# A change to a kernel

A Trainium2 kernel in Tile for eight cores. Each change is traced through the code before it is run; then its result is given, and at the end why.

## The inputs

From the reference program:

~~~python
kernel_name = 'mk_conv_seq_d2_conv_nchw64_1021e3'
~~~

The reference program's inputs, by name, type and shape, before any split over the cores:

~~~text
x: bfloat16 [16, 64, 64, 64]
L0_conv_conv_w1: bfloat16 [64, 64, 3, 3]
L0_conv_conv_b1: bfloat16 [64]
L0_conv_conv_w2: bfloat16 [64, 64, 3, 3]
L0_conv_conv_b2: bfloat16 [64]
L0_conv_in_proj_w: bfloat16 [64, 256]
L0_conv_conv1d_w: bfloat16 [128, 1, 4]
L0_conv_conv1d_b: bfloat16 [128]
L0_conv_x_proj_w: bfloat16 [128, 36]
L0_conv_dt_proj_w: bfloat16 [4, 128]
L0_conv_dt_proj_b: bfloat16 [128]
L0_conv_A_log: bfloat16 [128, 16]
L0_conv_D: bfloat16 [128]
L0_conv_out_proj_w: bfloat16 [128, 64]
L1_conv_w_cam: bfloat16 [64, 64]
L1_conv_w_q: bfloat16 [32, 64]
L1_conv_w_k: bfloat16 [32, 64]
L1_conv_w_v: bfloat16 [64, 64]
L1_conv_w_bn: bfloat16 [64, 128]
~~~

## The kernel

This version passes the check below.

~~~python
import concourse.bass as bass
import concourse.tile as tile
from concourse import mybir
from concourse.masks import make_identity
F32 = mybir.dt.float32
BF = mybir.dt.bfloat16
AF = mybir.ActivationFunctionType
ALU = mybir.AluOpType
AX = mybir.AxisListType
T = 1024
NCH = 4
NS = 16
def input_shard_spec():
    return {"x": (("core_a", "core_b", "hbm"), None, None, None)}
def kernel(tc, ins, outs):
    nc = tc.nc
    out = outs[0]
    with tc.sbuf_pool(name="sb", bufs=1) as sb, tc.psum_pool(name="ps", bufs=1) as ps:
        K(tc, nc, ins, out, sb, ps).run()
class Im:
    pass
class K:
    def __init__(self, tc, nc, ins, out, sb, ps):
        self.tc, self.nc, self.ins, self.out, self.sb, self.ps = tc, nc, ins, out, sb, ps
        self.pw = {k[8:]: v for k, v in ins.items() if k.startswith("L0_conv_")}
        self.aw = {k[8:]: v for k, v in ins.items() if k.startswith("L1_conv_")}
        self.n = 0
    def t(self, shape, dt, tag, bufs=1):
        self.n += 1
        return self.sb.tile(shape, dt, name=f"{tag}_{self.n}", tag=tag, bufs=bufs)
    def big(self):
        self.n += 1
        return self.ps.tile([128, 1024], F32, name=f"big_{self.n}", tag="big", bufs=2)
    def yb(self):
        self.n += 1
        return self.ps.tile([128, 1024], F32, name=f"y_{self.n}", tag="y", bufs=1)
    def mm(self, shape=(128, 512), dt=F32):
        self.n += 1
        return self.ps.tile(list(shape), dt, name=f"m_{self.n}", tag="m", bufs=1)
    def av(self):
        self.n += 1
        return self.ps.tile([128, 512], F32, name=f"av_{self.n}", tag="av", bufs=1)
    def job(self, pe, evac, eng="v", first=True):
        self.mq[0 if first else 1].append((pe, evac, eng))
    def tick(self, eng="va"):
        if self.mp is not None:
            ev, x, e = self.mp
            if e not in eng:
                return
            self.mp = None
            ev(x)
        for q in self.mq:
            if q:
                pe, ev, e = q.pop(0)
                self.mp = (ev, pe(), e)
                break
    def act(self, *a, **k):
        return self.tc.keep_in_program_order(self.nc.scalar.activation(*a, **k))
    def mul(self, *a, **k):
        return self.tc.keep_in_program_order(self.nc.tensor.matmul(*a, **k))
    def tra(self, *a, **k):
        return self.tc.keep_in_program_order(self.nc.tensor.transpose(*a, **k))
    def later(self, d, f):
        self.misc.setdefault(self.hs + d, []).append(f)
    def run_misc(self):
        for f in self.misc.pop(self.hs, []):
            f()
        self.tick()
    def run(self):
        self.misc, self.hs = {}, 0
        self.queue, self.mq, self.mp = [], ([], []), None
        self.t_dve = self.t_act = 0.0
        self.weights()
        self.conv_alloc()
        self.conv_weights(1)
        self.conv1(0, 16)
        self.conv1(16, 17)
        self.conv_weights(2)
        self.conv2(0, 16)
        self.rest_weights()
        im = [self.setup_image(0), self.setup_image(1)]
        self.pre(im[0], [0], [])
        steps = [(i, c, k) for i in range(2) for c in range(NCH) for k in range(NS // 2)]
        N = len(steps)
        def at(st, f):
            def g():
                if self.queue:
                    self.later(1, g)
                else:
                    f()
            self.misc.setdefault(2 * st, []).append(g)
        at(-2, lambda: self.conv1(17, 33))
        at(-1, lambda: self.conv2(16, 32))
        at(0, lambda: self.conv1(33, 49))
        at(1, lambda: self.conv2(32, 48))
        at(2, lambda: self.conv1(49, 64))
        at(3, lambda: self.pre(im[0], [1], [0, 1]))
        at(4, lambda: self.conv2(48, 64))
        at(6, lambda: self.pre(im[0], [2, 3], [2, 3]))
        at(9, lambda: self.pre(im[1], [0, 1], [0, 1]))
        at(13, lambda: self.pre(im[1], [2, 3], [2, 3]))
        self.S = {}
        for s in range(-3, N + 2):
            if s + 3 < N:
                i, c, k = steps[s + 3]
                self.loads(s + 3, im[i], c, k)
            if 0 <= s + 2 < N:
                self.da(s + 2)
            if 0 <= s + 1 < N:
                self.dbu(s + 1)
            for m in range(2):
                self.hs = 2 * s + m
                self.run_misc()
                if 0 <= s < N:
                    self.scan1(s, m)
                    self.fill(3.3, 1.04)
            if 0 <= s < N:
                self.hc(s)
            if 2 <= s <= N + 1:
                self.sums(s - 2)
                i, c, k = steps[s - 2]
                if k == NS // 2 - 1:
                    self.later(1, lambda i=i, c=c: self.post(im[i], c))
        while self.misc or self.queue or self.mp or any(self.mq):
            self.hs += 1
            self.run_misc()
            if self.queue:
                self.queue.pop(0)()
        self.send(im[0])
        self.send(im[1])
    def fill(self, dve, act):
        self.t_dve += dve
        self.t_act += act
        while self.queue and self.t_act + 0.9 <= self.t_dve:
            self.queue.pop(0)()
            self.t_act += 0.9
            self.tick("a")
        if not self.queue:
            self.t_act = max(self.t_act, self.t_dve)
    def weights(self):
        nc, t, pw, aw = self.nc, self.t, self.pw, self.aw
        self.xin = t([128, 64, 64], BF, "vT", 2)
        xf = self.ins["x"].rearrange("b c h w -> (b c) h w")
        for r0, r1 in ((0, 18), (18, 34), (34, 64)):
            nc.sync.dma_start(out=self.xin[:, r0:r1, :], in_=xf[:, r0:r1, :])
        self.wb, self.cw, self.cb, self.cbs = [], [], [], []
        for k in (1, 2):
            wb = t([128, 128, 9], BF, "h", 4)
            nc.vector.memset(wb[0:64, 64:128, :], 0.0)
            nc.vector.memset(wb[64:128, 0:64, :], 0.0)
            for im in range(2):
                nc.scalar.dma_start(
                    out=wb[64 * im:64 * im + 64, 64 * im:64 * im + 64, :].rearrange("p a b -> p (a b)"),
                    in_=pw[f"conv_w{k}"].rearrange("o i a b -> o (i a b)"))
            b0 = t([128, 1], BF, f"cb{k}b")
            for im in range(2):
                nc.scalar.dma_start(out=b0[64 * im:64 * im + 64, :], in_=pw[f"conv_b{k}"][:].unsqueeze(1))
            self.wb.append((wb, b0))
        idf = t([128, 128], F32, "idf")
        make_identity(nc, idf[:])
        idb = t([128, 128], BF, "idb")
        nc.vector.tensor_copy(idb[:], idf[:])
        self.idf, self.idb = idf, idb
    def conv_weights(self, k):
        nc, t = self.nc, self.t
        wb, b0 = self.wb[k - 1]
        wt = t([128, 9, 128], BF, f"cwt{k}")
        for n0, n1, tag in ((0, 5, "m"), (5, 9, "av")):
            p = self.ps.tile([128, 5, 128], BF, name=f"cwp{k}{n0}", tag=tag, bufs=1)
            for j in range(n0, n1):
                self.tra(p[:, j - n0, :], wb[:, :, j], self.idb[:])
            nc.vector.tensor_copy(wt[:, n0:n1, :], p[:, 0:n1 - n0, :])
        b1 = t([128, 1], F32, f"cb{k}f")
        nc.vector.tensor_copy(b1[:], b0[:])
        b2 = t([128, 1], F32, f"cb{k}s")
        nc.vector.tensor_scalar(b2[:], b1[:], 0.01, None, ALU.mult)
        self.cbs.append(b2)
        self.cw.append(wt)
        self.cb.append(b1)
    def rest_weights(self):
        nc, t, pw, aw = self.nc, self.t, self.pw, self.aw
        idf, idb = self.idf, self.idb
        win = t([128, 256], BF, "win")
        for im in range(2):
            nc.sync.dma_start(out=win[64 * im:64 * im + 64, :], in_=pw["in_proj_w"][:, :])
        self.win = win
        c1 = t([128, 128, 4], BF, "c1")
        nc.sync.dma_start(out=c1[:].rearrange("p d j -> p (d j)"),
                            in_=pw["conv1d_w"].rearrange("d a j -> (d a j)").unsqueeze(0).broadcast_to([128, 512]))
        wj = t([128, 4, 128], BF, "wj")
        for j in range(4):
            nc.vector.tensor_tensor(wj[:, j, :], win[:, 0:128], c1[:, :, j], ALU.mult)
        self.wj = wj
        def vec(name, key):
            b0 = t([128, 1], BF, name + "b")
            nc.sync.dma_start(out=b0[:], in_=pw[key][:].unsqueeze(1))
            b1 = t([128, 1], F32, name + "f")
            nc.vector.tensor_copy(b1[:], b0[:])
            return b1
        self.c1b = vec("c1bias", "conv1d_b")
        self.dtb = vec("dtbias", "dt_proj_b")
        Dv = vec("Dv", "D")
        self.diagD = t([128, 128], BF, "diagD")
        nc.vector.tensor_scalar(self.diagD[:], idf[:], Dv[:], None, ALU.mult)
        xp = t([128, 36], BF, "xp")
        nc.sync.dma_start(out=xp[:], in_=pw["x_proj_w"][:, :])
        self.xp = xp
        dtw = t([4, 128], BF, "dtw")
        nc.sync.dma_start(out=dtw[:], in_=pw["dt_proj_w"][:, :])
        p = self.mm((4, 128), BF)
        self.tra(p[:], xp[:, 0:4], idb[:])
        xpT = t([4, 128], BF, "xpT")
        nc.vector.tensor_copy(xpT[:], p[:])
        p = self.mm((128, 128))
        self.mul(p[:], xpT[:], dtw[:], start=True, stop=True)
        self.wdt = t([128, 128], BF, "wdt")
        nc.vector.tensor_copy(self.wdt[:], p[:])
        al = t([128, NS], BF, "al")
        alv = pw["A_log"].rearrange("(g d) n -> n d g", d=8)
        for n in range(NS):
            nc.sync.dma_start(out=al[8 * n:8 * n + 8, :], in_=alv[n])
        i8 = t([128, 8], F32, "i8")
        nc.vector.tensor_reduce(i8[:], idf[:].rearrange("p (n d) -> p d n", d=8), axis=AX.X, op=ALU.add)
        self.sel = t([128, 4, 32], BF, "sel")
        nc.vector.memset(self.sel[:], 0.0)
        for r in range(4):
            nc.vector.tensor_copy(self.sel[:, r, 8 * r:8 * r + 8], i8[:])
        alf = t([128, NS], F32, "alf")
        nc.vector.tensor_scalar(alf[:], al[:], 85.0, None, ALU.min)
        ae = t([128, NS], F32, "ae")
        self.act(ae[:], alf[:], AF.Exp)
        self.A = t([128, NS], F32, "A")
        nc.vector.tensor_scalar(self.A[:], ae[:], -1.0, None, ALU.mult)
        self.wo = t([128, 2, 64], BF, "wo")
        for im in range(2):
            nc.sync.dma_start(out=self.wo[:, im, :], in_=pw["out_proj_w"][:, :])
        wq = t([32, 64], BF, "wq")
        nc.sync.dma_start(out=wq[:], in_=aw["w_q"][:, :])
        wk = t([32, 64], BF, "wk")
        nc.sync.dma_start(out=wk[:], in_=aw["w_k"][:, :])
        p = self.mm((64, 64))
        self.mul(p[:], wq[:], wk[:], start=True, stop=True)
        self.gT = t([64, 2, 64], BF, "gT")
        nc.vector.tensor_copy(self.gT[:, 0, :], p[:])
        nc.vector.tensor_copy(self.gT[:, 1, :], p[:])
        ga = t([64, 64], F32, "gabs")
        g1 = t([64, 1], F32, "g1")
        self.act(ga[:], p[:], AF.Abs, accum_out=g1[:])
        p = self.mm((64, 64))
        self.tra(p[:], ga[:], idf[0:64, 0:64])
        g2 = t([64, 1], F32, "g2")
        nc.vector.tensor_reduce(g2[:], p[:], axis=AX.X, op=ALU.add)
        g3 = t([64, 1], F32, "g3")
        nc.vector.tensor_scalar(g3[:], g1[:], g2[:], 0.5, ALU.add, ALU.mult)
        self.gb = t([64, 128], F32, "gb")
        nc.vector.tensor_copy(self.gb[:], g3[:].to_broadcast([64, 128]))
        wc = t([64, 64], BF, "wc")
        nc.sync.dma_start(out=wc[:], in_=aw["w_cam"][:, :])
        self.wvc = t([64, 128], BF, "wvc")
        p = self.mm((64, 64), BF)
        self.tra(p[:], wc[:], idb[0:64, 0:64])
        nc.vector.tensor_copy(self.wvc[:, 64:128], p[:])
        wbn = t([64, 128], BF, "wbn")
        nc.sync.dma_start(out=wbn[:], in_=aw["w_bn"][:, :])
        p = self.mm((128, 64), BF)
        self.tra(p[:], wbn[:], idb[0:64, 0:64])
        self.wbnT = t([128, 64], BF, "wbnT")
        nc.vector.tensor_copy(self.wbnT[:], p[:])
        wv = t([128, 64], BF, "wv")
        nc.sync.dma_start(out=wv[64:128, :], in_=aw["w_v"][:, :])
        p = self.mm((64, 64))
        self.mul(p[:], wv[64:128, :], self.wbnT[64:128, :], start=True, stop=True)
        nc.vector.tensor_copy(self.wvc[:, 0:64], p[:])
    def conv_alloc(self):
        self.y1 = self.t([128, 64, 64], BF, "vT", 2)
        self.y2 = self.t([128, 64, 64], BF, "xk", 2)
    def conv1(self, r0, r1):
        self.conv(self.xin, self.y1, 0, r0, r1)
    def conv2(self, r0, r1):
        self.conv(self.y1, self.y2, 1, r0, r1)
    def conv(self, src, dst, k, row0, row1):
        nc, t = self.nc, self.t
        taps = [(1, 1)] + [(a, b) for a in range(3) for b in range(3) if (a, b) != (1, 1)]
        p = self.big()
        for r0 in range(row0, row1, 8):
            r1 = min(r0 + 8, row1)
            off = 64 * (r0 - row0)
            po = p[:, off:off + 64 * (r1 - r0)].rearrange("p (r w) -> p r w", w=64)
            for q, (dy, dx) in enumerate(taps):
                lo = max(r0, 1 - dy)
                hi = min(r1, 65 - dy)
                wl, wh = max(0, 1 - dx), min(64, 65 - dx)
                self.mul(
                    po[:, lo - r0:hi - r0, wl:wh], self.cw[k][:, dy * 3 + dx, :],
                    src[:, lo + dy - 1:hi + dy - 1, wl + dx - 1:wh + dx - 1],
                    start=(q == 0), stop=(q == 8))
        n = 64 * (row1 - row0)
        lo_ = t([128, T], F32, "da", 6)
        self.act(lo_[:, 0:n], p[:, 0:n], AF.Identity, bias=self.cbs[k][:], scale=0.01)
        nc.vector.scalar_tensor_tensor(dst[:, row0:row1, :].rearrange("p r w -> p (r w)"), p[:, 0:n],
                                       self.cb[k][:], lo_[:, 0:n], ALU.add, ALU.max)
    def setup_image(self, i):
        t = self.t
        im = Im()
        im.i = i
        im.u, im.zs, im.dr, im.acc = {}, {}, {}, {}
        im.xk = None
        im.carry = t([128, NS], BF, "carry", 2)
        im.xm = im.res = im.mc = None
        im.done = []
        return im
    def pre(self, im, us_of, zs_of):
        nc, t = self.nc, self.t
        i = im.i
        y = self.y2[64 * i:64 * i + 64].rearrange("p r w -> p (r w)")
        pt = slice(64 * i, 64 * i + 64)
        H = (slice(0, 512), slice(512, 1024))
        us = {}
        def store(name, c, src, rows):
            d = nc.dram_tensor(f"{name}_{i}_{c}", [rows, T], BF)
            nc.sync.dma_start(out=d[:, :], in_=src[:])
            im.dr.setdefault(c, {})[name] = d
        for c in us_of:
            us[c] = t([128, T], BF, "u", 2)
            p = self.big()
            for q in range(2):
                s0 = c * T + 512 * q
                for n, j in enumerate((3, 2, 1, 0)):
                    sh = 3 - j
                    lo = max(s0, sh)
                    self.mul(p[:, 512 * q + lo - s0:512 * q + 512], self.wj[pt, j, :],
                             y[:, lo - sh:s0 + 512 - sh], start=(n == 0), stop=(n == 3))
            self.act(us[c][:], p[:], AF.Silu, bias=self.c1b[:])
        for c in zs_of:
            z = t([128, T], BF, "zs", 2)
            p = self.big()
            for q in range(2):
                s0 = c * T + 512 * q
                self.mul(p[:, H[q]], self.win[pt, 128:256], y[:, s0:s0 + 512], start=True, stop=True)
            self.act(z[:], p[:], AF.Silu)
            store("zs", c, z, 128)
        chunks = us_of
        for n, c in enumerate(chunks):
            u = us[c]
            de = t([128, T], BF, "de", 2)
            p = self.big()
            for q in range(2):
                self.mul(p[:, H[q]], self.wdt[:], u[:, H[q]], start=True, stop=True)
            self.act(de[:], p[:], AF.Softplus, bias=self.dtb[:])
            store("de", c, de, 128)
            bcs = t([32, T], BF, "bcs", 2)
            p = self.big()
            for q in range(2):
                self.mul(p[0:32, H[q]], self.xp[:, 4:36], u[:, H[q]], start=True, stop=True)
            self.act(bcs[:], p[0:32, :], AF.Copy)
            store("bc", c, bcs, 32)
            du = t([128, T], BF, "du", 2)
            eng = nc.vector if c == 0 and i == 0 else nc.gpsimd
            eng.tensor_tensor(du[:], de[:], u[:], ALU.mult)
            store("du", c, du, 128)
            store("u", c, u, 128)
        self.t_act += 2.9 * len(chunks) + len(zs_of) + 3.9
    def loads(self, s, im, c, k):
        nc, t = self.nc, self.t
        o = Im()
        self.S[s] = o
        o.im, o.c, o.k = im, c, k
        dr = im.dr[c]
        de, du, bc = dr["de"], dr["du"], dr["bc"]
        if k == 0:
            im.br = t([128, T], BF, "br", 2)
            im.cr = t([128, T], BF, "cr", 2)
            nc.sync.dma_start(out=im.br[:], in_=bc[0:16, :].unsqueeze(1).broadcast_to([16, 8, T]))
            nc.sync.dma_start(out=im.cr[:], in_=bc[16:32, :].unsqueeze(1).broadcast_to([16, 8, T]))
        if k == 2:
            im.u[c] = t([128, T], BF, "ul", 2)
            nc.sync.dma_start(out=im.u[c][:], in_=dr["u"][:, :])
        if k == 7:
            im.zs[c] = t([128, T], BF, "zl", 2)
            nc.sync.dma_start(out=im.zs[c][:], in_=dr["zs"][:, :])
        o.br, o.cr = im.br, im.cr
        dev = de[:, :].rearrange("(j r d) t -> r d j t", r=4, d=8)
        duv = du[:, :].rearrange("(j r d) t -> r d j t", r=4, d=8)
        r, jj = k // 2, k % 2
        o.dl = t([128, 2, T], BF, "dl", 3)
        o.db = t([128, 2, T], BF, "db", 4)
        for tile_, view in ((o.dl, dev), (o.db, duv)):
            for m in range(2):
                nc.sync.dma_start(out=tile_[:, m, :],
                                  in_=view[r][:, 2 * jj + m, :].unsqueeze(0).broadcast_to([16, 8, T]))
    def dbu(self, s):
        o = self.S[s]
        eng = self.nc.gpsimd if s % 4 == 3 else self.nc.vector
        eng.tensor_tensor(o.db[:], o.db[:], o.br[:].unsqueeze(1).to_broadcast([128, 2, T]), ALU.mult)
    def da(self, s):
        o = self.S[s]
        o.da = []
        for m in range(2):
            g = 4 * (2 * (o.k % 2) + m) + o.k // 2
            d = self.t([128, T], F32, "da", 6)
            self.act(d[:], o.dl[:, m, :], AF.Exp, scale=self.A[:, g:g + 1])
            o.da.append(d)
    def scan1(self, s, m):
        nc = self.nc
        o = self.S[s]
        if m == 0:
            o.h = self.t([128, 2, T], BF, "h", 4)
        n = 2 * o.k + m
        init = 0.0 if o.c == 0 else o.im.carry[:, n:n + 1]
        nc.vector.tensor_tensor_scan(o.h[:, m, :], o.da[m][:], o.db[:, m, :], init, ALU.mult, ALU.add)
    def hc(self, s):
        nc = self.nc
        o = self.S[s]
        if o.c < NCH - 1:
            nc.gpsimd.tensor_copy(o.im.carry[:, 2 * o.k:2 * o.k + 2].unsqueeze(2), o.h[:, :, T - 1:T])
        nc.gpsimd.tensor_tensor(o.h[:], o.h[:], o.cr[:].unsqueeze(1).to_broadcast([128, 2, T]), ALU.mult)
    def sums(self, s):
        nc = self.nc
        o = self.S.pop(s)
        im, c = o.im, o.c
        r, jj = o.k // 2, o.k % 2
        if o.k == 0:
            im.py = self.yb()
            for q in range(2):
                self.mul(im.py[:, 512 * q:512 * q + 512], self.diagD[:], im.u[c][:, 512 * q:512 * q + 512],
                                 start=True, stop=False)
        for q in range(2):
            for m in range(2):
                j = 2 * jj + m
                self.mul(im.py[32 * j:32 * j + 32, 512 * q:512 * q + 512], self.sel[:, r, :],
                                 o.h[:, m, 512 * q:512 * q + 512], start=False, stop=(r == 3),
                                 tile_position=(0, 32 * j))
    def post(self, im, c):
        nc, t = self.nc, self.t
        sl = slice(T * c, T * c + T)
        H = (slice(0, 512), slice(512, 1024))
        eng = "a" if im.i == 0 else "v"
        yg = t([128, T], BF, "yg", 1)
        nc.vector.tensor_tensor(yg[:], im.py[:], im.zs[c][:], ALU.mult)
        x1 = t([128, T], BF, "x1", 1)
        if im.xk is None:
            im.xk = t([128, 4096], BF, "xk", 2)
            im.qp = t([128, 4096], BF, "qp", 2)
            im.vT = t([128, 32, 192], BF, "vT", 2)
            nc.gpsimd.memset(im.vT[:, :, 64:128], 1.0)
        def out_proj(q):
            def pe():
                p = self.mm()
                self.mul(p[:], self.wo[:].rearrange("p a b -> p (a b)"), yg[:, H[q]], start=True, stop=True)
                return p
            def evac(p):
                self.evac(im, x1[:, H[q]], p[:])
                if q == 1:
                    self.later(1, bound)
            self.job(pe, evac, eng)
        def bound():
            xm = t([64, 1], F32, "xm", 4)
            nc.vector.tensor_reduce(xm[:], x1[0:64, :], axis=AX.X, op=ALU.max, apply_absolute_value=True)
            if im.xm is not None:
                xn = t([64, 1], F32, "xm", 4)
                nc.vector.tensor_tensor(xn[:], xm[:], im.xm[:], ALU.max)
                xm = xn
            im.xm = xm
            x2 = t([64, 1], F32, "x2", 2)
            nc.vector.tensor_tensor(x2[:], xm[:], xm[:], ALU.mult)
            def pe():
                p = self.mm((128, 1))
                self.mul(p[:], self.gb[:], x2[:], start=True, stop=True)
                return p
            def evac(p):
                s = t([128, 1], F32, "s", 2)
                nc.vector.tensor_scalar(s[:], p[:], 30.0, None, ALU.is_le)
                im.s = s
                nc.vector.tensor_scalar(im.xk[:, sl], x1[:], s[:], None, ALU.mult)
                for q in range(2):
                    qproj(q)
                for h in range(2):
                    values(h)
            self.later(1, lambda: self.job(pe, evac))
        def qproj(q):
            def pe():
                p = self.mm()
                self.mul(p[:], self.gT[:].rearrange("p a b -> p (a b)"), x1[0:64, H[q]], start=True, stop=True)
                return p
            def evac(p):
                dst = im.qp[:, T * c + 512 * q:T * c + 512 * q + 512]
                if im.i == 0:
                    self.act(dst, p[:], AF.Copy, scale=im.s[:])
                    self.t_act += 0.5
                else:
                    nc.vector.tensor_scalar(dst, p[:], im.s[:], None, ALU.mult)
            self.job(pe, evac, eng)
        def values(h):
            m0 = 8 * c + 4 * h
            def pe():
                p = self.mm()
                for q in range(4):
                    m = m0 + q
                    self.mul(p[:, 128 * q:128 * q + 128], im.xk[0:64, 128 * m:128 * m + 128], self.wvc[:],
                             start=True, stop=True)
                return p
            def evac(p):
                dst = im.vT[:, m0:m0 + 4, :].rearrange("p a (b e) -> p a b e", b=3)[:, :, 0:3:2, :]
                self.evac(im, dst, p[:].rearrange("p (a b e) -> p a b e", a=4, b=2))
                if h == 1:
                    self.queue += self.attn_units(im, c)
                    if c == NCH - 1:
                        self.later(1, lambda: self.channel(im))
            self.job(pe, evac, eng)
        for q in range(2):
            out_proj(q)
    def evac(self, im, dst, src):
        if im.i == 0:
            self.act(dst, src, AF.Copy)
            self.t_act += 0.5
        else:
            self.nc.vector.tensor_copy(dst, src)
    def attn_units(self, im, c):
        nc, t = self.nc, self.t
        last = c == NCH - 1
        units = []
        for qb in range(2 * c + 2):
            m0, m1 = (0, 8 * c + 8) if qb >= 2 * c else (8 * c, 8 * c + 8)
            units += [(qb, m, m == m0, m == m1 - 2) for m in range(m0, m1, 2)]
        pes = {}
        cur = [None]
        evac = [None]
        def energy(j):
            qb, m, _, _ = units[j]
            pes[j] = self.big()
            for g in range(2):
                self.mul(pes[j][:, 512 * g:512 * g + 512],
                                 im.xk[64 * g:64 * g + 64, 128 * (m + g):128 * (m + g) + 128],
                                 im.qp[64 * g:64 * g + 64, 512 * qb:512 * qb + 512], start=True, stop=True)
        def unit(j):
            qb, m, first, end = units[j]
            if j == 0:
                energy(0)
                energy(1)
            pt = t([128, 1024], BF, "P", 3)
            self.act(pt[:], pes.pop(j)[:], AF.Exp)
            if j + 2 < len(units):
                energy(j + 2)
            if evac[0] is not None:
                evac[0]()
                evac[0] = None
            if first:
                cur[0] = self.av()
            po = cur[0]
            for g in range(2):
                self.mul(po[:], im.vT[:, m + g, 0:128], pt[:, 512 * g:512 * g + 512],
                                 start=(first and g == 0), stop=(end and g == 1))
            if end:
                def ev():
                    a = t([128, 512], F32, "acc", 9)
                    self.act(a[:], po[:], AF.Copy)
                    self.t_act += 0.48
                    if qb in im.acc:
                        nc.gpsimd.tensor_tensor(a[:], a[:], im.acc[qb][:], ALU.add)
                    im.acc[qb] = a
                    if last:
                        im.done.append(qb)
                        if im.mc is not None:
                            self.finals(im)
                if j == len(units) - 1:
                    ev()
                else:
                    evac[0] = ev
        return [lambda j=j: unit(j) for j in range(len(units))]
    def channel(self, im):
        nc, t = self.nc, self.t
        e0 = t([64, 64], F32, "ce0", 2)
        e = t([64, 64], F32, "ce", 2)
        sm = t([64, 1], F32, "csm", 2)
        nm = t([64, 1], F32, "cnm", 2)
        def energy():
            p = self.mm((64, 64))
            for m in range(32):
                self.mul(p[:], im.vT[:, m, 128:192], im.vT[:, m, 128:192], start=(m == 0), stop=(m == 31))
            return p
        def rowmax(p):
            mx = t([64, 1], F32, "cmx", 2)
            nc.vector.tensor_copy(e0[:], p[:])
            nc.vector.tensor_reduce(mx[:], e0[:], axis=AX.X, op=ALU.max)
            nc.vector.tensor_scalar(nm[:], mx[:], -1.0, None, ALU.mult)
            self.later(2, lambda: self.act(e[:], e0[:], AF.Exp, bias=nm[:], accum_out=sm[:]))
            self.later(3, normalise)
        def normalise():
            r = t([64, 1], F32, "crc", 2)
            nc.vector.reciprocal(r[:], sm[:])
            at = t([64, 64], BF, "cat", 2)
            nc.vector.tensor_scalar(at[:], e[:], r[:], None, ALU.mult)
            def pe():
                p = self.mm((64, 64))
                self.mul(p[:], at[:], self.wbnT[0:64, :], start=True, stop=True)
                return p
            def evac(p):
                im.mc = t([64, 64], BF, "mc", 2)
                nc.vector.tensor_copy(im.mc[:], p[:])
                self.finals(im)
            self.later(1, lambda: self.job(pe, evac))
        self.job(energy, rowmax)
    def finals(self, im):
        done, im.done = im.done, []
        for qb in done:
            self.final(im, qb)
    def final(self, im, qb):
        nc, t = self.nc, self.t
        a = im.acc[qb]
        w = [None]
        def pe0():
            p = self.mm((128, 4, 128))
            for j in range(4):
                self.tra(p[:, j, :], a[:, 128 * j:128 * j + 128], self.idf[:])
            return p
        def evac0(p):
            r = t([128, 4], F32, "fr", 2)
            nc.vector.reciprocal(r[:], p[:, :, 64])
            w[0] = t([128, 4, 64], BF, "fw", 3)
            nc.vector.tensor_tensor(w[0][:], p[:, :, 0:64], r[:].unsqueeze(2).to_broadcast([128, 4, 64]), ALU.mult)
            self.later(1, lambda: self.job(pe1, evac1))
        def pe1():
            pf = self.mm((64, 512))
            qs = slice(512 * qb, 512 * qb + 512)
            self.mul(pf[:], im.mc[:], im.xk[0:64, qs], start=True, stop=False)
            self.mul(pf[:], self.idb[0:64, 0:64], im.xk[0:64, qs], start=False, stop=False)
            for j in range(4):
                self.mul(pf[:, 128 * j:128 * j + 128], w[0][:, j, :], self.idb[:], start=False, stop=(j == 3))
            return pf
        def evac1(pf):
            if im.res is None:
                im.mine = nc.dram_tensor(f"mine_{im.i}", [64, 4096], BF)
            im.res = t([64, 512], BF, "res", 2)
            nc.vector.tensor_copy(im.res[:], pf[:])
            nc.sync.dma_start(out=im.mine[:, 512 * qb:512 * qb + 512], in_=im.res[:])
        self.job(pe0, evac0, first=False)
    def send(self, im):
        nc = self.nc
        from concourse.kernels.custom_comms.mesh import tile_mesh_allgather_device
        ev = nc.dram_tensor(f"every_{im.i}", [8, 64, 4096], BF)
        tile_mesh_allgather_device(self.tc, ev[:, :, :], im.mine[:, :], replica_groups=[list(range(8))])
        o = self.out.rearrange("(r i) c h w -> r i c (h w)", i=2)
        nc.sync.dma_start(out=o[:, im.i], in_=ev[:, :, :])
~~~

## The check

Each version is built for the chip and then run in the instruction-level simulator with its race detector on. The run must end, and the outputs must be finite and agree with the reference within bounds. A version can fail by a data race, a semaphore race, a deadlock, NaN or inf, wrong values, a read of memory that it has not written, or a refusal by the build. The simulator fills memory that was never written with NaN and refuses most reads of bytes that still belong to an earlier tile. Tile gives a tile its slot at its first write; tiles of one tag take their slots in the order in which the code first writes them, while other ready work may be reordered; a deadlock over slots is found when the kernel is built. The race detector takes semaphore waits and drains, with what follows from them, as order. Queue order serves between TensorE's matmuls and transposes, except in the row-tile case below; on another engine it does not order a compute instruction's write after an earlier compute instruction's read, whatever the distance. It also counts as data races, when nothing orders them, two engines on one PSUM bank and 32-partition quadrant, reads included; two matmuls from different row tiles of one tiling mode into one bank and quadrant; and two Pool instructions in which different Q7 cores both read or both write the same 16 partitions, the cores being counted from each operand's start partition. A wait on an engine's compute instruction covers its earlier compute instructions. Most reads of SBUF or PSUM bytes last written under another tensor's name are refused, padding included.

## Change 1, to the kernel above

~~~diff
--- before.py
+++ after.py
@@ -19,9 +19,23 @@
         K(tc, nc, ins, out, sb, ps).run()
 class Im:
     pass
+class InOrder:
+    def __init__(self, tc, eng):
+        self.tc, self.eng = tc, eng
+    def __getattr__(self, name):
+        f = getattr(self.eng, name)
+        def g(*a, **k):
+            return self.tc.keep_in_program_order(f(*a, **k))
+        return g
+class Engines:
+    def __init__(self, tc, nc):
+        self.dram_tensor = nc.dram_tensor
+        for e in ("tensor", "vector", "scalar", "gpsimd", "sync"):
+            setattr(self, e, InOrder(tc, getattr(nc, e)))
 class K:
     def __init__(self, tc, nc, ins, out, sb, ps):
-        self.tc, self.nc, self.ins, self.out, self.sb, self.ps = tc, nc, ins, out, sb, ps
+        self.tc, self.nc, self.ins, self.out, self.sb, self.ps = tc, Engines(tc, nc), ins, out, sb, ps
+        self.raw = nc
         self.pw = {k[8:]: v for k, v in ins.items() if k.startswith("L0_conv_")}
         self.aw = {k[8:]: v for k, v in ins.items() if k.startswith("L1_conv_")}
         self.n = 0
@@ -54,12 +68,6 @@
                 pe, ev, e = q.pop(0)
                 self.mp = (ev, pe(), e)
                 break
-    def act(self, *a, **k):
-        return self.tc.keep_in_program_order(self.nc.scalar.activation(*a, **k))
-    def mul(self, *a, **k):
-        return self.tc.keep_in_program_order(self.nc.tensor.matmul(*a, **k))
-    def tra(self, *a, **k):
-        return self.tc.keep_in_program_order(self.nc.tensor.transpose(*a, **k))
     def later(self, d, f):
         self.misc.setdefault(self.hs + d, []).append(f)
     def run_misc(self):
@@ -157,7 +165,7 @@
                 nc.scalar.dma_start(out=b0[64 * im:64 * im + 64, :], in_=pw[f"conv_b{k}"][:].unsqueeze(1))
             self.wb.append((wb, b0))
         idf = t([128, 128], F32, "idf")
-        make_identity(nc, idf[:])
+        make_identity(self.raw, idf[:])
         idb = t([128, 128], BF, "idb")
         nc.vector.tensor_copy(idb[:], idf[:])
         self.idf, self.idb = idf, idb
@@ -168,7 +176,7 @@
         for n0, n1, tag in ((0, 5, "m"), (5, 9, "av")):
             p = self.ps.tile([128, 5, 128], BF, name=f"cwp{k}{n0}", tag=tag, bufs=1)
             for j in range(n0, n1):
-                self.tra(p[:, j - n0, :], wb[:, :, j], self.idb[:])
+                self.nc.tensor.transpose(p[:, j - n0, :], wb[:, :, j], self.idb[:])
             nc.vector.tensor_copy(wt[:, n0:n1, :], p[:, 0:n1 - n0, :])
         b1 = t([128, 1], F32, f"cb{k}f")
         nc.vector.tensor_copy(b1[:], b0[:])
@@ -208,11 +216,11 @@
         dtw = t([4, 128], BF, "dtw")
         nc.sync.dma_start(out=dtw[:], in_=pw["dt_proj_w"][:, :])
         p = self.mm((4, 128), BF)
-        self.tra(p[:], xp[:, 0:4], idb[:])
+        self.nc.tensor.transpose(p[:], xp[:, 0:4], idb[:])
         xpT = t([4, 128], BF, "xpT")
         nc.vector.tensor_copy(xpT[:], p[:])
         p = self.mm((128, 128))
-        self.mul(p[:], xpT[:], dtw[:], start=True, stop=True)
+        self.nc.tensor.matmul(p[:], xpT[:], dtw[:], start=True, stop=True)
         self.wdt = t([128, 128], BF, "wdt")
         nc.vector.tensor_copy(self.wdt[:], p[:])
         al = t([128, NS], BF, "al")
@@ -228,7 +236,7 @@
         alf = t([128, NS], F32, "alf")
         nc.vector.tensor_scalar(alf[:], al[:], 85.0, None, ALU.min)
         ae = t([128, NS], F32, "ae")
-        self.act(ae[:], alf[:], AF.Exp)
+        self.nc.scalar.activation(ae[:], alf[:], AF.Exp)
         self.A = t([128, NS], F32, "A")
         nc.vector.tensor_scalar(self.A[:], ae[:], -1.0, None, ALU.mult)
         self.wo = t([128, 2, 64], BF, "wo")
@@ -239,15 +247,15 @@
         wk = t([32, 64], BF, "wk")
         nc.sync.dma_start(out=wk[:], in_=aw["w_k"][:, :])
         p = self.mm((64, 64))
-        self.mul(p[:], wq[:], wk[:], start=True, stop=True)
+        self.nc.tensor.matmul(p[:], wq[:], wk[:], start=True, stop=True)
         self.gT = t([64, 2, 64], BF, "gT")
         nc.vector.tensor_copy(self.gT[:, 0, :], p[:])
         nc.vector.tensor_copy(self.gT[:, 1, :], p[:])
         ga = t([64, 64], F32, "gabs")
         g1 = t([64, 1], F32, "g1")
-        self.act(ga[:], p[:], AF.Abs, accum_out=g1[:])
+        self.nc.scalar.activation(ga[:], p[:], AF.Abs, accum_out=g1[:])
         p = self.mm((64, 64))
-        self.tra(p[:], ga[:], idf[0:64, 0:64])
+        self.nc.tensor.transpose(p[:], ga[:], idf[0:64, 0:64])
         g2 = t([64, 1], F32, "g2")
         nc.vector.tensor_reduce(g2[:], p[:], axis=AX.X, op=ALU.add)
         g3 = t([64, 1], F32, "g3")
@@ -258,18 +266,18 @@
         nc.sync.dma_start(out=wc[:], in_=aw["w_cam"][:, :])
         self.wvc = t([64, 128], BF, "wvc")
         p = self.mm((64, 64), BF)
-        self.tra(p[:], wc[:], idb[0:64, 0:64])
+        self.nc.tensor.transpose(p[:], wc[:], idb[0:64, 0:64])
         nc.vector.tensor_copy(self.wvc[:, 64:128], p[:])
         wbn = t([64, 128], BF, "wbn")
         nc.sync.dma_start(out=wbn[:], in_=aw["w_bn"][:, :])
         p = self.mm((128, 64), BF)
-        self.tra(p[:], wbn[:], idb[0:64, 0:64])
+        self.nc.tensor.transpose(p[:], wbn[:], idb[0:64, 0:64])
         self.wbnT = t([128, 64], BF, "wbnT")
         nc.vector.tensor_copy(self.wbnT[:], p[:])
         wv = t([128, 64], BF, "wv")
         nc.sync.dma_start(out=wv[64:128, :], in_=aw["w_v"][:, :])
         p = self.mm((64, 64))
-        self.mul(p[:], wv[64:128, :], self.wbnT[64:128, :], start=True, stop=True)
+        self.nc.tensor.matmul(p[:], wv[64:128, :], self.wbnT[64:128, :], start=True, stop=True)
         nc.vector.tensor_copy(self.wvc[:, 0:64], p[:])
     def conv_alloc(self):
         self.y1 = self.t([128, 64, 64], BF, "vT", 2)
@@ -290,13 +298,13 @@
                 lo = max(r0, 1 - dy)
                 hi = min(r1, 65 - dy)
                 wl, wh = max(0, 1 - dx), min(64, 65 - dx)
-                self.mul(
+                self.nc.tensor.matmul(
                     po[:, lo - r0:hi - r0, wl:wh], self.cw[k][:, dy * 3 + dx, :],
                     src[:, lo + dy - 1:hi + dy - 1, wl + dx - 1:wh + dx - 1],
                     start=(q == 0), stop=(q == 8))
         n = 64 * (row1 - row0)
         lo_ = t([128, T], F32, "da", 6)
-        self.act(lo_[:, 0:n], p[:, 0:n], AF.Identity, bias=self.cbs[k][:], scale=0.01)
+        self.nc.scalar.activation(lo_[:, 0:n], p[:, 0:n], AF.Identity, bias=self.cbs[k][:], scale=0.01)
         nc.vector.scalar_tensor_tensor(dst[:, row0:row1, :].rearrange("p r w -> p (r w)"), p[:, 0:n],
                                        self.cb[k][:], lo_[:, 0:n], ALU.add, ALU.max)
     def setup_image(self, i):
@@ -316,9 +324,9 @@
         pt = slice(64 * i, 64 * i + 64)
         H = (slice(0, 512), slice(512, 1024))
         us = {}
-        def store(name, c, src, rows):
+        def store(name, c, src, rows, eng=nc.scalar):
             d = nc.dram_tensor(f"{name}_{i}_{c}", [rows, T], BF)
-            nc.sync.dma_start(out=d[:, :], in_=src[:])
+            eng.dma_start(out=d[:, :], in_=src[:])
             im.dr.setdefault(c, {})[name] = d
         for c in us_of:
             us[c] = t([128, T], BF, "u", 2)
@@ -328,16 +336,16 @@
                 for n, j in enumerate((3, 2, 1, 0)):
                     sh = 3 - j
                     lo = max(s0, sh)
-                    self.mul(p[:, 512 * q + lo - s0:512 * q + 512], self.wj[pt, j, :],
+                    self.nc.tensor.matmul(p[:, 512 * q + lo - s0:512 * q + 512], self.wj[pt, j, :],
                              y[:, lo - sh:s0 + 512 - sh], start=(n == 0), stop=(n == 3))
-            self.act(us[c][:], p[:], AF.Silu, bias=self.c1b[:])
+            self.nc.scalar.activation(us[c][:], p[:], AF.Silu, bias=self.c1b[:])
         for c in zs_of:
             z = t([128, T], BF, "zs", 2)
             p = self.big()
             for q in range(2):
                 s0 = c * T + 512 * q
-                self.mul(p[:, H[q]], self.win[pt, 128:256], y[:, s0:s0 + 512], start=True, stop=True)
-            self.act(z[:], p[:], AF.Silu)
+                self.nc.tensor.matmul(p[:, H[q]], self.win[pt, 128:256], y[:, s0:s0 + 512], start=True, stop=True)
+            self.nc.scalar.activation(z[:], p[:], AF.Silu)
             store("zs", c, z, 128)
         chunks = us_of
         for n, c in enumerate(chunks):
@@ -345,19 +353,20 @@
             de = t([128, T], BF, "de", 2)
             p = self.big()
             for q in range(2):
-                self.mul(p[:, H[q]], self.wdt[:], u[:, H[q]], start=True, stop=True)
-            self.act(de[:], p[:], AF.Softplus, bias=self.dtb[:])
+                self.nc.tensor.matmul(p[:, H[q]], self.wdt[:], u[:, H[q]], start=True, stop=True)
+            self.nc.scalar.activation(de[:], p[:], AF.Softplus, bias=self.dtb[:])
             store("de", c, de, 128)
             bcs = t([32, T], BF, "bcs", 2)
             p = self.big()
             for q in range(2):
-                self.mul(p[0:32, H[q]], self.xp[:, 4:36], u[:, H[q]], start=True, stop=True)
-            self.act(bcs[:], p[0:32, :], AF.Copy)
+                self.nc.tensor.matmul(p[0:32, H[q]], self.xp[:, 4:36], u[:, H[q]], start=True, stop=True)
+            self.nc.scalar.activation(bcs[:], p[0:32, :], AF.Copy)
             store("bc", c, bcs, 32)
             du = t([128, T], BF, "du", 2)
-            eng = nc.vector if c == 0 and i == 0 else nc.gpsimd
+            first = c == 0 and i == 0
+            eng = nc.vector if first else nc.gpsimd
             eng.tensor_tensor(du[:], de[:], u[:], ALU.mult)
-            store("du", c, du, 128)
+            store("du", c, du, 128, nc.sync if first else nc.gpsimd)
             store("u", c, u, 128)
         self.t_act += 2.9 * len(chunks) + len(zs_of) + 3.9
     def loads(self, s, im, c, k):
@@ -398,7 +407,7 @@
         for m in range(2):
             g = 4 * (2 * (o.k % 2) + m) + o.k // 2
             d = self.t([128, T], F32, "da", 6)
-            self.act(d[:], o.dl[:, m, :], AF.Exp, scale=self.A[:, g:g + 1])
+            self.nc.scalar.activation(d[:], o.dl[:, m, :], AF.Exp, scale=self.A[:, g:g + 1])
             o.da.append(d)
     def scan1(self, s, m):
         nc = self.nc
@@ -422,12 +431,12 @@
         if o.k == 0:
             im.py = self.yb()
             for q in range(2):
-                self.mul(im.py[:, 512 * q:512 * q + 512], self.diagD[:], im.u[c][:, 512 * q:512 * q + 512],
+                self.nc.tensor.matmul(im.py[:, 512 * q:512 * q + 512], self.diagD[:], im.u[c][:, 512 * q:512 * q + 512],
                                  start=True, stop=False)
         for q in range(2):
             for m in range(2):
                 j = 2 * jj + m
-                self.mul(im.py[32 * j:32 * j + 32, 512 * q:512 * q + 512], self.sel[:, r, :],
+                self.nc.tensor.matmul(im.py[32 * j:32 * j + 32, 512 * q:512 * q + 512], self.sel[:, r, :],
                                  o.h[:, m, 512 * q:512 * q + 512], start=False, stop=(r == 3),
                                  tile_position=(0, 32 * j))
     def post(self, im, c):
@@ -446,7 +455,7 @@
         def out_proj(q):
             def pe():
                 p = self.mm()
-                self.mul(p[:], self.wo[:].rearrange("p a b -> p (a b)"), yg[:, H[q]], start=True, stop=True)
+                self.nc.tensor.matmul(p[:], self.wo[:].rearrange("p a b -> p (a b)"), yg[:, H[q]], start=True, stop=True)
                 return p
             def evac(p):
                 self.evac(im, x1[:, H[q]], p[:])
@@ -465,7 +474,7 @@
             nc.vector.tensor_tensor(x2[:], xm[:], xm[:], ALU.mult)
             def pe():
                 p = self.mm((128, 1))
-                self.mul(p[:], self.gb[:], x2[:], start=True, stop=True)
+                self.nc.tensor.matmul(p[:], self.gb[:], x2[:], start=True, stop=True)
                 return p
             def evac(p):
                 s = t([128, 1], F32, "s", 2)
@@ -480,12 +489,12 @@
         def qproj(q):
             def pe():
                 p = self.mm()
-                self.mul(p[:], self.gT[:].rearrange("p a b -> p (a b)"), x1[0:64, H[q]], start=True, stop=True)
+                self.nc.tensor.matmul(p[:], self.gT[:].rearrange("p a b -> p (a b)"), x1[0:64, H[q]], start=True, stop=True)
                 return p
             def evac(p):
                 dst = im.qp[:, T * c + 512 * q:T * c + 512 * q + 512]
                 if im.i == 0:
-                    self.act(dst, p[:], AF.Copy, scale=im.s[:])
+                    self.nc.scalar.activation(dst, p[:], AF.Copy, scale=im.s[:])
                     self.t_act += 0.5
                 else:
                     nc.vector.tensor_scalar(dst, p[:], im.s[:], None, ALU.mult)
@@ -496,7 +505,7 @@
                 p = self.mm()
                 for q in range(4):
                     m = m0 + q
-                    self.mul(p[:, 128 * q:128 * q + 128], im.xk[0:64, 128 * m:128 * m + 128], self.wvc[:],
+                    self.nc.tensor.matmul(p[:, 128 * q:128 * q + 128], im.xk[0:64, 128 * m:128 * m + 128], self.wvc[:],
                              start=True, stop=True)
                 return p
             def evac(p):
@@ -511,7 +520,7 @@
             out_proj(q)
     def evac(self, im, dst, src):
         if im.i == 0:
-            self.act(dst, src, AF.Copy)
+            self.nc.scalar.activation(dst, src, AF.Copy)
             self.t_act += 0.5
         else:
             self.nc.vector.tensor_copy(dst, src)
@@ -529,7 +538,7 @@
             qb, m, _, _ = units[j]
             pes[j] = self.big()
             for g in range(2):
-                self.mul(pes[j][:, 512 * g:512 * g + 512],
+                self.nc.tensor.matmul(pes[j][:, 512 * g:512 * g + 512],
                                  im.xk[64 * g:64 * g + 64, 128 * (m + g):128 * (m + g) + 128],
                                  im.qp[64 * g:64 * g + 64, 512 * qb:512 * qb + 512], start=True, stop=True)
         def unit(j):
@@ -538,7 +547,7 @@
                 energy(0)
                 energy(1)
             pt = t([128, 1024], BF, "P", 3)
-            self.act(pt[:], pes.pop(j)[:], AF.Exp)
+            self.nc.scalar.activation(pt[:], pes.pop(j)[:], AF.Exp)
             if j + 2 < len(units):
                 energy(j + 2)
             if evac[0] is not None:
@@ -548,12 +557,12 @@
                 cur[0] = self.av()
             po = cur[0]
             for g in range(2):
-                self.mul(po[:], im.vT[:, m + g, 0:128], pt[:, 512 * g:512 * g + 512],
+                self.nc.tensor.matmul(po[:], im.vT[:, m + g, 0:128], pt[:, 512 * g:512 * g + 512],
                                  start=(first and g == 0), stop=(end and g == 1))
             if end:
                 def ev():
                     a = t([128, 512], F32, "acc", 9)
-                    self.act(a[:], po[:], AF.Copy)
+                    self.nc.scalar.activation(a[:], po[:], AF.Copy)
                     self.t_act += 0.48
                     if qb in im.acc:
                         nc.gpsimd.tensor_tensor(a[:], a[:], im.acc[qb][:], ALU.add)
@@ -576,14 +585,14 @@
         def energy():
             p = self.mm((64, 64))
             for m in range(32):
-                self.mul(p[:], im.vT[:, m, 128:192], im.vT[:, m, 128:192], start=(m == 0), stop=(m == 31))
+                self.nc.tensor.matmul(p[:], im.vT[:, m, 128:192], im.vT[:, m, 128:192], start=(m == 0), stop=(m == 31))
             return p
         def rowmax(p):
             mx = t([64, 1], F32, "cmx", 2)
             nc.vector.tensor_copy(e0[:], p[:])
             nc.vector.tensor_reduce(mx[:], e0[:], axis=AX.X, op=ALU.max)
             nc.vector.tensor_scalar(nm[:], mx[:], -1.0, None, ALU.mult)
-            self.later(2, lambda: self.act(e[:], e0[:], AF.Exp, bias=nm[:], accum_out=sm[:]))
+            self.later(2, lambda: self.nc.scalar.activation(e[:], e0[:], AF.Exp, bias=nm[:], accum_out=sm[:]))
             self.later(3, normalise)
         def normalise():
             r = t([64, 1], F32, "crc", 2)
@@ -592,7 +601,7 @@
             nc.vector.tensor_scalar(at[:], e[:], r[:], None, ALU.mult)
             def pe():
                 p = self.mm((64, 64))
-                self.mul(p[:], at[:], self.wbnT[0:64, :], start=True, stop=True)
+                self.nc.tensor.matmul(p[:], at[:], self.wbnT[0:64, :], start=True, stop=True)
                 return p
             def evac(p):
                 im.mc = t([64, 64], BF, "mc", 2)
@@ -611,7 +620,7 @@
         def pe0():
             p = self.mm((128, 4, 128))
             for j in range(4):
-                self.tra(p[:, j, :], a[:, 128 * j:128 * j + 128], self.idf[:])
+                self.nc.tensor.transpose(p[:, j, :], a[:, 128 * j:128 * j + 128], self.idf[:])
             return p
         def evac0(p):
             r = t([128, 4], F32, "fr", 2)
@@ -622,10 +631,10 @@
         def pe1():
             pf = self.mm((64, 512))
             qs = slice(512 * qb, 512 * qb + 512)
-            self.mul(pf[:], im.mc[:], im.xk[0:64, qs], start=True, stop=False)
-            self.mul(pf[:], self.idb[0:64, 0:64], im.xk[0:64, qs], start=False, stop=False)
+            self.nc.tensor.matmul(pf[:], im.mc[:], im.xk[0:64, qs], start=True, stop=False)
+            self.nc.tensor.matmul(pf[:], self.idb[0:64, 0:64], im.xk[0:64, qs], start=False, stop=False)
             for j in range(4):
-                self.mul(pf[:, 128 * j:128 * j + 128], w[0][:, j, :], self.idb[:], start=False, stop=(j == 3))
+                self.nc.tensor.matmul(pf[:, 128 * j:128 * j + 128], w[0][:, j, :], self.idb[:], start=False, stop=(j == 3))
             return pf
         def evac1(pf):
             if im.res is None:
~~~

### Trace

1. The diff, in order.
- `InOrder` and `Engines` wrap tensor, vector, scalar, gpsimd and sync, so every call through `self.nc` passes its instruction to `tc.keep_in_program_order`. `self.raw` keeps the bare object.
- `act`, `mul` and `tra` are removed. Their callers now use `self.nc.scalar.activation`, `self.nc.tensor.matmul` and `self.nc.tensor.transpose`, with the same operands.
- `make_identity` takes `self.raw` and touches `idf`.
- `store` in `pre` moves from sync to a chosen queue: scalar by default, and sync or gpsimd for `du`. It touches DRAM tensors zs, de, bc, du and u.
- No shape, tag, buffer count or index changes.

2. Names and operands. `self.raw = nc` is set in `__init__`, before `run()` calls `weights`. `Engines` gives `dram_tensor` and five engines; the class uses only those names on `self.nc` (`nc.vector`, `nc.scalar`, `nc.gpsimd`, `nc.tensor`, `nc.sync`, `nc.dram_tensor`). `send` takes `self.tc`, which stays bare. In `store`, the default `eng=nc.scalar` is evaluated when `pre` runs, after `nc` is bound. The two meanings of `eng` in `pre` do not collide, since the loop's local `eng` is not the parameter of `store`. This closes.

3. The moved stores. Plain copies of bf16 to bf16 go out on scalar, sync and gpsimd. The Trainium skill's DMA page allows plain copies on all of these queues. Does another queue lose an order that `loads` needs? `loads` reads `dr["de"]`, written by the store under the same DRAM tensor, and Tile tracks that dependency and makes the semaphore. This closes by the tracked read-after-write, not by the queue.

4. What the ordering takes away. Before, only ACT and PE instructions issued through `act`, `mul` and `tra` were held to program order. VectorE, GpSimd and the DMA queues could be reordered when ready. Now VectorE is held as well. The question is whether some tile's first write needs a slot that is freed only by a VectorE instruction standing later in the code than a VectorE instruction waiting on that write. Tags have to be tried one at a time.

5. PSUM tags. For `m`, one buffer: `tick` runs `ev(x)` before it issues the next `pe()`, so the reader stands before the next writer. For `av`, one buffer: `unit` runs `evac[0]()` before `cur[0] = self.av()`. For `y`, one buffer: `post` is put at `later(1)`. For chunk 0, k = 7 is step 7, summed at s = 9, where hs = 19; `post` runs at hs = 20, at the start of s = 10, and the next `yb()` comes in `sums(8)` at the end of s = 10. For `big`, two buffers: two energy tiles stay live between units, but `g()` defers convs and `pre` with `if self.queue: self.later(1, g)`. All four close.

6. `db` (4) and `dl` (3). At s, `loads(s + 3)` writes db of s+3 while s, s+1 and s+2 are live, which makes four. The db of s-1 was read by `scan1(s - 1, m)` one iteration earlier. dl of s+3 needs the slot of dl of s, read by `da(s)` at iteration s-2. These close.

7. `da` (6 slots, F32 [128, 1024]). It has two users: `da(s + 2)` writes two tiles for each step, and `conv` writes `lo_` with `t([128, T], F32, "da", 6)`. Order of first writes from the start:
- conv1(0,16), conv1(16,17) and conv2(0,16): three `lo_`, each read by its own `scalar_tensor_tensor` in the same call.
- s = -2: `da(0)` writes two. Then hs = -4 runs conv1(17,33), with one `lo_`. Live after it: 2.
- s = -1: `da(1)` writes two. Then hs = -2 runs conv2(16,32), with one `lo_`. Live after it: 4.
- s = 0: `da(2)` writes two. Live: da(0), da(1) and da(2), two each, which is 6 of 6.

8. Next in s = 0, with m = 0: `self.hs = 0`, and `self.run_misc()` stands before `self.scan1(s, m)`. Key 0 holds `at(0, lambda: self.conv1(33, 49))`. Could it be deferred? `self.queue` is filled only by `attn_units`, reached from `values` after a `post`, which first runs at s = 10. The queue is empty, so `f()` runs now.

9. conv1(33,49) then asks for a seventh live `da` tile:
`self.nc.scalar.activation(lo_[:, 0:n], p[:, 0:n], AF.Identity, ...)` is its first write. All six slots belong to da(0), da(1) and da(2). The only readers of da(0) are `scan1(0, 0)` and `scan1(0, 1)`, via `o.da[m][:]`, both after the conv in the code. da(1) and da(2) are read later still. So the ACT write waits for `scan1(0, 0)`.

10. Can `scan1(0, 0)` run first? Its inputs are ready: da(0) was written at s = -2, and db(0) was multiplied by `dbu(0)` at s = -1. In the earlier version VectorE was free to issue it ahead. Now the conv's
`nc.vector.scalar_tensor_tensor(dst..., p[:, 0:n], self.cb[k][:], lo_[:, 0:n], ALU.add, ALU.max)`
is a kept VectorE instruction standing before `nc.vector.tensor_tensor_scan(o.h[:, m, :], o.da[m][:], ...)`, also kept. It reads `lo_`.
The chain is: `lo_` write (ACT) waits for a da slot; the slot waits for `scan1(0, 0)`; the scan waits in VectorE program order behind `scalar_tensor_tensor`; that instruction waits for `lo_`. The cycle is closed.

11. Is there an escape through another slot? The earlier `lo_` tiles are already released and their slots reused in the count of step 7. Taking `lo_` before da(2) is excluded: tiles of a tag are first written in code order, and ACT is kept in order as well. No schedule avoids the cycle.

12. Middle and last trips. Key 2 (`conv2(32, 48)`), key 4 (`conv1(49, 64)`) and key 8 (`conv2(48, 64)`) meet the same count: da of s, s+1 and s+2 fill six slots before `scan1(s, 0)`. Trips with no conv close: da(s+2) reuses the slots of da(s-1), read one iteration earlier. At the end, s = 63, `da` is not called because s + 2 = 65 is not below N = 64.

13. Weighing. The moved stores and the wrapper names close. The certain fault is the slot cycle on tag `da` at s = 0, present on every schedule once VectorE is held to code order. Since Tile assigns slots while building, the forecast is a deadlock found at the build, before any value is computed.

Verdict before the run: it deadlocks (chance of passing: 4 in 100).

### Result

The version deadlocked.

~~~text
concourse.bass_interp.DeadlockException: Deadlock detected!
Tile db_97_474 (needed by I-477, InstDMACopy from kernel.py::28) is waiting for a slot of tag 'db' of pool 'sb' (bufs=4); all of that tag's slots are held by db_75_363, db_77_369, db_84_403, db_90_436.
Tile da_94_465 (needed by I-466, InstActivation from kernel.py::28) is waiting for a slot of tag 'da' of pool 'sb' (bufs=6); all of that tag's slots are held by da_78_374, da_79_376, da_85_408, da_86_410, da_91_441, da_92_443.
If the tiles on a line above must be live at the same time, raise bufs= for their tag or give some of them another tag.
Core 0, ins I-467, InstTensorScalarPtr from kernel.py::28 deadlocked waiting for instruction I-466, InstActivation from kernel.py::28 to complete in instruction I-467
Core 0, ins I-469, InstTensorScalarPtr from kernel.py::28 deadlocked waiting for instruction I-467, InstTensorScalarPtr from kernel.py::28 to start in instruction I-469
Core 0, ins I-480, InstActivation from kernel.py::28 dea
~~~

## Trying a fix

Steps 9 and 10 found this. `da_94` is `lo_`, written by I-466; da_78 to da_92 are da(0), da(1) and da(2); I-467 is the `scalar_tensor_tensor`, and I-469 likely the scan. `db_97` in `loads(4)` waits on the same scan. The message is cut. The repair must free one `da` slot ahead of each conv in code order.

~~~diff
--- before.py
+++ after.py
@@ -97,5 +97,5 @@
                 else:
                     f()
-            self.misc.setdefault(2 * st, []).append(g)
+            self.misc.setdefault(2 * st + 1, []).append(g)
         at(-2, lambda: self.conv1(17, 33))
         at(-1, lambda: self.conv2(16, 32))
~~~

With odd keys, `scan1(s, 0)` precedes each conv, so five `da` tiles are live and `lo_` is the sixth; it is read before the next `da` call. The convs and `pre` keep their sequence, and `pre` at 3 (hs 7) still precedes the loads of chunk 1 at s = 5. The last `pre`, at hs 27, comes before the attention queue fills at hs 29. No space is added. Another wait hidden by the first deadlock remains the risk. Chance of passing: 85 in 100.

The patched version passed the check.

The run confirms that the odd keys end the slot cycle; it was simulated, not run on a chip. The patch cures the fault, giving up the conv's place ahead of `scan1(s, 0)`. "The repair must free one `da` slot ahead of each conv" is false: the convs at -2 and -1 had free slots. For the same reason "`scan1(s, 0)` precedes each conv, so five `da` tiles are live" holds only from s = 0 on: no scan runs ahead of the first two convs, and two and four tiles are live there. Another tag for `lo_` would also keep it off the held slots, if the space allowed. `at` also moves each `pre`, which takes no `da` tile; that part was not tested alone.

## Why change 1 failed

A tile's first write needs a slot whose last reader does not stand, on an engine held to program order, behind an instruction that waits for that write. The rule comes from slots being given at first writes, in code order within a tag. The `lo_` lines stand in the passing kernel too. There only `act`, `mul` and `tra` were kept in order, so the scan could be scheduled ahead of the conv's vector instruction.

On a chip. The build stops while the instructions are being ordered, so no program exists and nothing reaches a chip.

The trace in hindsight. The forecast was right. Steps 7 to 10 decided it and hold: the live `da` tiles count two, four, then six, and the next one waits. That the last instruction of step 10's chain is the scan is likely, since the message prints only its class. Step 12's further places, keys 2, 4 and 8, recount to the same six held slots but were not reached; the patched version moves them too. The doubt of step 3 about the moved stores is settled by the patched version, which keeps them and passes. The trace named no second fault, and none showed.

To carry over. When a change holds one more engine to program order, count each tag's live tiles at every first write, and check that the reader which frees a slot does not stand later on that engine than an instruction waiting for the write.
